# Transformer block with rotary attention and expert-choice mixture-of-experts layer

A Trainium2 kernel in raw Bass, and a series of changes to it. Each change is traced through the code, then its result is given.

The kernel walks over eight blocks of rows. For each block `b` the engines run their own `attend`, in which the tensor engine computes scores and weighted values, the scalar engine takes the exponentials into three rotating `probs` buffers, and the vector engine copies `o_ps` out. In the cycles of one block the vector, pool and tensor engines also normalise and project the next block and finish the previous one, through job tables such as `NEXT_JOBS` and `PREV_JOBS`. The sync engine moves parts, stacks and sums through DRAM, and after the last block a loop over `E * UNITS` runs the expert layer. Hand-placed semaphores order everything, including vector instructions among themselves.

## The inputs

The reference program's inputs, by name, type and shape:

~~~text
L0_attn_x: float32 [8, 1024, 256]
L0_attn_ln_w: float32 [256]
L0_attn_ln_b: float32 [256]
L0_attn_Wq: float32 [256, 256]
L0_attn_bq: float32 [256]
L0_attn_Wk: float32 [256, 256]
L0_attn_bk: float32 [256]
L0_attn_Wv: float32 [256, 256]
L0_attn_bv: float32 [256]
L0_attn_Wo: float32 [256, 256]
L0_attn_bo: float32 [256]
L0_ffn_gate_w: float32 [256, 8]
L0_ffn_Wg: float32 [8, 256, 512]
L0_ffn_Wu: float32 [8, 256, 512]
L0_ffn_Wd: float32 [8, 512, 256]
~~~

## The kernel

This version passes the check below. Parts that the changes do not touch are left out, as marked.

~~~python
import itertools
from contextlib import ExitStack
import concourse.bass as bass
import numpy as np
from concourse import mybir
ACT = mybir.ActivationFunctionType
ALU = mybir.AluOpType
AX_X = mybir.AxisListType.X
F32 = mybir.dt.float32
F32R = mybir.dt.float32r
BF16 = mybir.dt.bfloat16
U32 = mybir.dt.uint32
P = 128
LN_EPS = 1e-5
NHEAD = 16
NEXPERT = 8
DMA = 16
HPG = 4
KEYS_W = 32
NPART = 2
LANE = 64
LANES = P // LANE
NPAIR = HPG // LANES
RING = 3
PROBS = 3
KEPT = 3
SCORE_LIMIT = 78.0
VALUE_LIMIT = 20.0
class Tally:
    def __init__(self, sem, per):
        self.sem, self.per, self.base, self.count, self.limit = sem, per, 0, 0, per
    def start(self, n, spans=1):
        self.base, self.count, self.limit = n * self.per, 0, spans * self.per
# ... lines 34 to 37 left out
    def skip(self, eng, n):
        eng.sem_inc(self.sem, n)
        self.count += n
# ... lines 41 to 45 left out
    def end(self):
        assert self.count == self.limit, (self.count, self.limit)
def build(nc, x, ln_w, ln_b, wq_t, wk_t, wv_t, wo_t, bq, bk, bv, bo, gate_w, wg, wu, wd,
          cos, sin, ident, row0, heads, out):
    T, D = x.shape
    NB = 8
    S = T // NB
    TT = S // P
    DC = D // P
    HALF = S // 2
    HT = HALF // P
    HD = D // NHEAD
    HR = HD // 2
    NG = NHEAD // HPG
    KT = S // P
    STEPS = NG * 2 * KT
    ROWS = 3 * HD
    SHIFT = ROWS
    FULL = ROWS + NPART
    SCALE = float(HD) ** -0.5
    E = NEXPERT
    CAP = 2 * S // E
    BE = NB * E
    LISTS = 2 * BE
    F = wg.shape[2]
    FC = F // P
    q_dram = nc.dram_tensor("q_parts", (NB, NPART, 2, HR, NHEAD, S), F32).ap()
    k_dram = nc.dram_tensor("k_parts", (NB, NPART, 2, HR, NHEAD, S), F32).ap()
    shift_dram = nc.dram_tensor("shift_parts", (NB, NG, NPART, HPG * KT, P), F32).ap()
    o_dram = nc.dram_tensor("o_sums", (NB, 2, NG, HPG, 2, HD, HALF), F32).ap()
    rec_dram = nc.dram_tensor("den_recs", (NB, 2, NHEAD, HALF), F32).ap()
    xn_dram = nc.dram_tensor("xn_rows", (T, D), F32).ap()
    outer = ExitStack()
    with outer:
        def sem(name):
            return outer.enter_context(nc.semaphore(name))
        def keep(name, shape, dt):
            return outer.enter_context(nc.sbuf_tensor(name, shape, dt))
# ... lines 84 to 90 left out
def program(nc, ctx, g):
# ... lines 92 to 94 left out
    SLOTS = 4 * P
    ST = SLOTS // P
    HALVES = CAP // P
    UNITS = NB * HALVES // ST
    COLS = NB * HALVES
    GATE, UP, DOWN = range(3)
    WEIGHTS = 3
# ... lines 102 to 105 left out
    def sb(name, shape, dt=F32):
        return ctx.enter_context(nc.sbuf_tensor(name, shape, dt))
    def ps(name, shape):
        return ctx.enter_context(nc.psum_tensor(name, shape, F32))
    def sem(name):
        return ctx.enter_context(nc.semaphore(name))
    w_hi = [sb(f"w_hi{i}", [P, DC, D], F32R) for i in range(4)]
    w_lo = [sb(f"w_lo{i}", [P, DC, D], F32R) for i in range(4)]
    WQ, WK, WV, WO = range(4)
# ... lines 115 to 124 left out
    bound = sb("bound", [1, NB])
    xin, xn, z = (sb(n, [P, HT, D]) for n in ("xin", "xn", "z"))
    stats = sb("stats", [P, HT, 6])
    mv1, mv2 = sb("mv1", [P, HT, 2]), sb("mv2", [P, HT, 2])
    ve1, ve2 = sb("ve1", [P, HT]), sb("ve2", [P, HT])
    rstd1, rstd2 = sb("rstd1", [P, HT]), sb("rstd2", [P, HT])
    grown, offset = sb("grown", [P, KEPT, TT]), sb("offset", [P, KEPT, TT])
    xnT = sb("xnT", [P, DC, HALF])
    znT = sb("znT", [P, DC, HALF])
    zn_hi, zn_lo = sb("zn_hi", [P, DC, S], F32R), sb("zn_lo", [P, DC, S], F32R)
    lg_max, lg_sum, lg_rec = (sb(n, [P, HT]) for n in ("lg_max", "lg_sum", "lg_rec"))
    lg, lg_exp = sb("lg", [P, HT, E]), sb("lg_exp", [P, HT, E])
    gate_sum = sb("gate_sum", [P, E])
    moments_of = sb("moments_of", [P, 2, HT])
    moments = stats[:, 0:2, 0:HT]
    qk = sb("qk", [P, 4, HALF])
    rot = sb("rot", [P, 4, HALF])
    square = [sb(f"square{i}", [P, HALF], BF16) for i in range(4)]
    parts = [sb(f"parts{i}", [P, NPART, 2, HALF], F32R) for i in range(2)]
    v_sb = sb("v_sb", [P, KT, D])
    q_stack = [sb(f"q_stack{i}", [P, NPAIR, S], F32R) for i in range(2)]
    k_stack = [sb(f"k_stack{i}", [P, NPAIR, S], F32R) for i in range(2)]
    v_ones = [sb(f"v_ones{i}", [P, KT, HPG, KEYS_W]) for i in range(2)]
    probs = [sb(f"probs{i}", [P, HPG, HALF]) for i in range(PROBS)]
    row_max = sb("row_max", [P, HPG * KT])
    neg_max = sb("neg_max", [HPG * KT, P])
# ... lines 151 to 157 left out
    top_scores = znT[0:LISTS, 0, :]
    gate_wide = base[:, :, :].rearrange("p t (d e) -> p (t d) e", e=E)
    late_x, late_xn = (probs[1][:, i:i + 2, :].rearrange("p i (t n) -> p (i t) n", n=D) for i in (0, 2))
    late_z = probs[2][:, 0:2, :].rearrange("p i (t n) -> p (i t) n", n=D)
    score = [ps(f"score{i}", [P, 2, HALF]) for i in range(RING)]
    o_ps = ps("o_ps", [P, HALF])
    side = ps("side", [P, HALF])
    def wide(half):
        return half.rearrange("p (c n) -> p c n", c=DC)
    def tall(half):
        return half.rearrange("p (f n) -> p f n", f=FC)
# ... lines 169 to 173 left out
    w_raw = [xin[:, :, :].rearrange("p (c a) n -> p c (a n)", c=DC),
             xn[:, :, :].rearrange("p (c a) n -> p c (a n)", c=DC), z[:, :, :]]
    low_part = parts[0][:, :, :, :].rearrange("p k a n -> p k (a n)")
    we_hi = [[wide(zn_hi[:, 0, :]), wide(zn_hi[:, 1, :]), tall(zn_lo[:, 0, :])],
             [wide(q_stack[0][:, 0, :]), wide(q_stack[0][:, 1, :]), tall(q_stack[1][:, 0, :])]]
    we_lo = [[wide(zn_lo[:, 1, :]), wide(low_part[:, 0, :]), tall(low_part[:, 1, :])],
# ... lines 180 to 188 left out
    def rows_ps(t):
        return (d_ps[0], d_ps[1], g_ps[(FC - 1) % 2], u_ps[(FC - 1) % 2])[t][:, 0:D]
# ... lines 191 to 237 left out
    HPC = P // HD
    QUARTERS = S // (2 * P)
    CONSTS, TABLES = 9, 4
    CYCLES, PAIRS = STEPS // 2, STEPS * NPAIR
    GROUP_PAIRS = PAIRS // NG
    assert (NB * PAIRS - 1) % RING == 0
    FIRST_JOBS = (("x", 0, 0), ("x", 0, 1), ("z", 0, 0), ("z", 0, 1), ("logits", 0), ("qk", 0, 0), ("qk", 0, 1),
# ... lines 245 to 247 left out
    NEXT_JOBS = {4: ("z", 0, 0), 5: ("z", 0, 1), 6: ("logits", 0),
                 7: ("qk", 0, 0), 8: ("qk", 0, 1), 10: ("qk", 0, 2), 12: ("qk", 0, 3), 14: ("z", 1, 0), 16: ("z", 1, 1), 17: ("logits", 1), 18: ("square", 0),
                 19: ("qk", 1, 0), 20: ("qk", 1, 1), 21: ("qk", 1, 2), 22: ("qk", 1, 3),
                 24: ("v", 0), 25: ("v", 1), 26: ("v", 2), 27: ("v", 3), 28: ("square", 1), 29: ("peak",)}
    SECOND_JOBS = {c + (c < 9): job for c, job in NEXT_JOBS.items()}
    PREV_JOBS = {9: ("wo", 0), 15: ("wo", 1), 23: ("wo", 2), 30: ("wo", 3)}
    LAST_JOBS = {0: ("top",), 9: ("wo", 0), 15: ("wo", 1), 23: ("wo", 2), 27: ("lists",), 30: ("wo", 3)}
    LONG_JOBS = ("qk", "v", "wo")
    END_JOBS = (("wo", 0), ("wo", 1), ("wo", 2), ("wo", 3))
    NFIRST, NNEXT = len(FIRST_JOBS), len(NEXT_JOBS) + len(PREV_JOBS)
    class Jobs:
        def __init__(self, base, by_cycle, order=None):
            self.base, self.by_cycle = base, by_cycle
# ... lines 261 to 268 left out
    def jobs_of(b):
        if isinstance(b, int) and b == 0:
            return Jobs(NFIRST, SECOND_JOBS)
        base = b * NNEXT + (NFIRST + len(NEXT_JOBS) - NNEXT)
        if isinstance(b, int) and b == NB - 1:
            return Jobs(base, LAST_JOBS)
        return Jobs(base, {**NEXT_JOBS, **PREV_JOBS})
    def by_act(job):
        return job[0] in ("x", "z", "qk")
# ... lines 278 to 282 left out
    NACT = sum(by_act(job) for job in FIRST_JOBS)
    last_jobs = jobs_of(NB - 1)
    end_jobs = Jobs(last_jobs.base + len(LAST_JOBS), None, END_JOBS)
    def jobs_drained(n, job):
        return (first_jobs if n == 0 else jobs_of(n - 1)).drained(job)
    def first_raw(th, k):
        return qk[:, k, :] if th == 0 else (rec, num)[k // 2][:, k % 2, :]
    FIRST_BANKS = tuple(score[i][:, w, :] for i in range(RING) for w in range(2)) + (o_ps[:, :], side[:, :])
    LISTS_CYCLE = 26
    LOW_CYCLE = (28, 29, 30)
    END_BANKS = {("wo", q): (q // 2, q % 2) for q in range(QUARTERS)}
    ROUTER_CYCLE = (9, 19)
    SPLIT_CYCLE, LAST_SPLIT_CYCLE = (7, 8, 17, 18), (7, 8, 14, 18)
    LIMIT = (SCORE_LIMIT / SCALE) ** 2
    LIMIT_BITS = int(np.float32(LIMIT).view(np.int32))
    PARTS_DMA = 2 * DMA
    STACK_DMA = 4 * LANES * DMA
    SHIFT_DMA = LANES * DMA
    O_DMA = (HPG + 1) * DMA
    TOP_OPS = 3 * CAP // 8
    TOPS_OF_CYCLE = (0, 5, 5, 5, 4, 4, 4, 0, 0, 4, 4, 5, 5, 5, 0, 3, 5, 4, 0, 4, 5, 5, 5, 5, 4, 4, 2, 0, 0, 0, 0, 0)
    TOPS_DONE = (0, *itertools.accumulate(TOPS_OF_CYCLE))
    assert TOPS_DONE[LISTS_CYCLE + 1] == TOP_OPS and len(TOPS_OF_CYCLE) == CYCLES
    def ring_of(b, p):
        return (b * PAIRS + p + 1) % RING
    def probs_of(b, s):
        return (b * STEPS + s) % PROBS
    raw_weights = [probs[0][:, i, :].rearrange("p (c n) -> p c n", c=DC) for i in range(4)]
    def need(eng, s, value):
        if not isinstance(value, int) or value > 0:
            eng.wait_ge(s, value)
    def hold(eng, s, value):
        need(eng, s, value)
        if not isinstance(value, int):
            eng.sem_inc(passed, 1)
    def scores_wide(eng, b):
# ... lines 319 to 321 left out
    def passes_on(eng, *counts):
        for s, n in counts:
            eng.sem_inc(s, n)
    block = ctx.enter_context(nc.Block())
    @block.sync
    def _(sp):
        consts = ((ident_sb[:, :], g["ident"]),
                  (lnw_sb[:, :], g["ln_w"]),
                  (lnb_sb[:, :], g["ln_b"]),
                  (gate_sb[:, :, 0:E], g["gate_w"].rearrange("(c p) e -> p c e", p=P)),
                  (bq_sb[:, :], g["bq"]),
                  (bk_sb[:, :], g["bk"]),
                  (heads_sb[:, :], g["heads"]),
                  (row0_sb[0:BE, :], g["row0"]), (row0_sb[BE:LISTS, :], g["row0"]))
        tables = ((cos_sb[:, :], g["cos"]), (sin_sb[:, :], g["sin"]),
                  (bv_sb[:, :], g["bv"].partition_broadcast(P)),
                  (bo_sb[:, :], g["bo"].partition_broadcast(P)))
        assert len(consts) == CONSTS and len(tables) == TABLES
        sp.dma_start(xin[:, :, :], x[0:HALF, :].rearrange("(t p) n -> p t n", p=P)).then_inc(first_x_in, DMA)
        sp.wait_ge(gate_cleared, 1)
        for to, of in consts:
            sp.dma_start(to, of).then_inc(const_in, DMA)
        for to, of in tables:
            sp.dma_start(to, of).then_inc(table_in, DMA)
        sp.dma_start(gate_wide, g["gate_w"].partition_broadcast(P)).then_inc(gate_in, DMA)
        def load_stack(b, hg, th=None, which=(0, 1)):
            par = hg % 2
            cols = slice(0, S) if th is None else slice(th * HALF, (th + 1) * HALF)
            loaded = stack_in[par] if th is None else early_in if th == 0 else late_in[which[0]]
            for w in range(LANES):
                heads, row = slice(hg * HPG + w, (hg + 1) * HPG, LANES), w * LANE
                if 0 in which:
                    sp.dma_start(q_stack[par][row:row + 2 * HD, :, cols].bitcast(F32),
                                 q_dram[b, :, :, :, heads, cols].rearrange("p a i h n -> (p a i) h n"))\
                      .then_inc(loaded, DMA)
                    sp.dma_start(q_stack[par][row + 2 * HD:row + 3 * HD, :, cols].bitcast(F32),
                                 q_dram[b, 0, :, :, heads, cols].rearrange("a i h n -> (a i) h n"))\
                      .then_inc(loaded, DMA)
                if 1 in which:
                    sp.dma_start(k_stack[par][row:row + HD, :, cols].bitcast(F32),
                                 k_dram[b, 0, :, :, heads, cols].rearrange("a i h n -> (a i) h n"))\
                      .then_inc(loaded, DMA)
                    sp.dma_start(k_stack[par][row + HD:row + 3 * HD, :, cols].bitcast(F32),
                                 k_dram[b, :, :, :, heads, cols].rearrange("p a i h n -> (p a i) h n"))\
                      .then_inc(loaded, DMA)
        def store_part(n, th, src):
            dram, landed = (q_dram, k_dram)[src], part_out[src] if n == 0 else parts_out
            sp.dma_start(dram[n, :, :, :, :, th * HALF:(th + 1) * HALF].rearrange("p a i h n -> (i h) (p a) n"),
                         parts[src][:, :, :, :].bitcast(F32).rearrange("k p a n -> k (p a) n")).then_inc(landed, DMA)
# ... lines 371 to 374 left out
        def shift_rows(b, hg, wide):
            u = b * NG + hg
            with sp.If(wide):
                hold(sp, shift_ready, u + 1)
                sp.dma_start(shift_dram[b, hg].rearrange("c t n -> t c n"), shift[:, :, :].bitcast(F32))\
                  .then_inc(shift_out, DMA)
                hold(sp, shift_out, DMA * (u + 1))
                for w in range(LANES):
                    sp.dma_start(q_stack[hg % 2][w * LANE + SHIFT:w * LANE + FULL, :, :].bitcast(F32),
                                 shift_dram[b, hg].rearrange("c (i w t) n -> w c i (t n)", i=NPAIR, w=LANES)[w])\
                      .then_inc(shift_in, DMA)
            with sp.Else():
                passes_on(sp, (shift_out, DMA), (shift_in, SHIFT_DMA))
        def store_o(b, il):
            i = b * 2 * NG + il
            hold(sp, o_copied, i + 1)
            to, of = o_dram[b, il % 2, il // 2], o_sb[il % 2]
            sp.dma_start(to[:, 1, 0, :], of[HD:P:KEYS_W, :]).then_inc(o_out[il % 2], DMA)
            for j in range(HPG):
                sp.dma_start(to[j, 0, :, :], of[j * KEYS_W:j * KEYS_W + HD, :]).then_inc(o_out[il % 2], DMA)
        def load_den(d, qh):
            hold(sp, o_out[qh], O_DMA * NG * (d + 1))
            eighths = P // NHEAD
            sp.dma_start(den[:, :], o_dram[d, qh, :, :, 1, 0, :].rearrange("g j (c n) -> (g j) c n", c=eighths))\
              .then_inc(den_in, DMA)
        def load_num(d, qh):
            hold(sp, at_split, QUARTERS * d + 2 * qh)
            for c in range(DC):
                sp.dma_start(num[:, c, :], o_dram[d, qh, 2 * c:2 * c + 2, :, 0].rearrange("g j r n -> (g j) r n"))\
                  .then_inc(sums_in, DMA)
        def load_base(d):
            need(sp, gate_summed, 1)
            hold(sp, y_out, 2 * DMA * d)
            rows = x[bass.ds(d * S, S), :].rearrange("(t p) n -> p t n", p=P)
            sp.dma_start(base[:, :, :], rows).then_inc(base_in, DMA)
        def spread_rec(d, qh):
            hold(sp, den_done, 2 * d + qh + 1)
            sp.dma_start(rec_dram[d, qh].rearrange("h (c n) -> (h c) n", c=P // NHEAD), den_rec[:, :])\
              .then_inc(rec_out, DMA)
            hold(sp, rec_out, DMA * (2 * d + qh + 1))
            for c in range(DC):
                src = rec_dram[d, qh, c * HPC:(c + 1) * HPC].unsqueeze(1).to_broadcast([HPC, HD, HALF])
                sp.dma_start(rec[:, c, :], src).then_inc(sums_in, DMA)
        def store_y(d, hf, jobs):
            rows = out[bass.ds(d * S, S), :].rearrange("(t p) n -> p t n", p=P)
            hold(sp, side_free, jobs.done(("wo", 2 * hf + 1)))
            sp.dma_start(rows[:, hf * HT:(hf + 1) * HT, :], base[:, hf * HT:(hf + 1) * HT, :])\
              .then_inc(y_out, DMA)
        def first_stack(n):
            hold(sp, parts_out, (n + 1) * 2 * PARTS_DMA)
            load_stack(n, 0)
        def load_weights(e):
            for raw, dram in zip(w_raw, (wg, wu, wd)):
                sp.dma_start(raw, dram[e].rearrange("(c p) n -> p c n", p=P)).then_inc(w_in, DMA)
        def attend(b, nxt, prev):
            wide = scores_wide(sp, b)
            jobs = jobs_of(b)
            shift_rows(b, 0, wide)
            if prev is not None:
                store_o(prev, 2 * NG - 1)
                load_den(prev, 1)
            hold(sp, exp_done, b * PAIRS)
            load_stack(b, 1)
            if prev is not None:
                load_base(prev)
            store_o(b, 0)
            hold(sp, exp_done, b * PAIRS + GROUP_PAIRS)
            shift_rows(b, 1, wide)
            load_stack(b, 2)
            if prev is not None:
                load_num(prev, 1)
                spread_rec(prev, 1)
            store_o(b, 1)
            store_o(b, 2)
            if nxt is not None:
                store_parts(nxt, 0)
            else:
                sp.wait_ge(xn_out, 2 * DMA * NB)
                sp.wait_ge(side_free, jobs.base)
                load_weights(0)
            hold(sp, exp_done, b * PAIRS + 2 * GROUP_PAIRS)
            shift_rows(b, 2, wide)
            load_stack(b, 3)
            if prev is not None:
                store_y(prev, 0, jobs)
            store_o(b, 3)
            store_o(b, 4)
            hold(sp, exp_done, b * PAIRS + 3 * GROUP_PAIRS)
            shift_rows(b, 3, wide)
            store_o(b, 5)
            if nxt is not None:
                store_parts(nxt, 1)
                first_stack(nxt)
            store_o(b, 6)
            load_den(b, 0)
            load_num(b, 0)
            spread_rec(b, 0)
            if prev is not None:
                store_y(prev, 1, jobs)
        sp.wait_ge(ones_set, 4)
        for src, ready in enumerate((q_ready, parts_ready)):
            sp.wait_ge(ready, 1)
            store_part(0, 0, src)
        for src in range(2):
            sp.wait_ge(part_out[src], DMA)
            load_stack(0, 0, 0, (src,))
        for src, ready in ((1, parts_ready), (0, q_ready)):
            sp.wait_ge(ready, 2)
            store_part(0, 1, src)
            sp.wait_ge(part_out[src], 2 * DMA)
            load_stack(0, 0, 1, (src,))
        passes_on(sp, (parts_out, 2 * PARTS_DMA))
        attend(0, 1, None)
        for b in range(1, NB - 1):
            attend(b, b + 1, b - 1)
        attend(NB - 1, None, NB - 2)
        store_o(NB - 1, 2 * NG - 1)
        load_den(NB - 1, 1)
        load_base(NB - 1)
# ... lines 494 to 506 left out
    def _(pool):
        pool.memset(gate_sb[:, :, :], 0.0).then_inc(gate_cleared, 1)
        pool.dma_start(late_x, x[HALF:S, :].rearrange("(t p) n -> p t n", p=P)).then_inc(late_x_in, DMA)
        pool.memset(minus_half[:, :], -0.5).then_inc(const_set, 1)
        pool.memset(k_stack[1][:, :, :].bitcast(F32), 1.0).then_inc(ones_set, 1)
        pool.memset(q_stack[1][:, :, :].bitcast(F32), 0.0).then_inc(ones_set, 1)
        def load_x(n, th):
            hold(pool, xn_ready, 2 * n + th)
# ... lines 515 to 526 left out
        def store_xn(n, th):
            hold(pool, xn_ready, 2 * n + th + 1)
            out_rows = xn_dram[bass.ds(n * S + th * HALF, HALF), :].rearrange("(t p) n -> p t n", p=P)
            pool.dma_start(out_rows, late_xn if n == 0 and th == 1 else xn[:, :, :]).then_inc(xn_out, DMA)
        def set_v(b, hg):
            hold(pool, pv_done, (b * NG + hg - 1) * 2 * KT)
            if b == 0 and hg == 1:
                pool.wait_ge(const_set, 3)
            pool.tensor_copy(v_ones[hg % 2][:, :, :, 0:HD],
                             v_sb[:, :, hg * HPG * HD:(hg + 1) * HPG * HD]
# ... lines 537 to 561 left out
        def attend(b, nxt, prev):
            if nxt is not None:
                deviations(nxt, 0)
                load_x(nxt, 1)
                store_xn(nxt, 0)
            set_v(b, 1)
            if nxt is not None:
                deviations(nxt, 1)
                store_xn(nxt, 1)
            set_v(b, 2)
            if nxt is not None:
                squares(nxt, 0)
            set_v(b, 3)
            if nxt is not None:
                squares(nxt, 1)
                if nxt + 1 < NB:
                    load_x(nxt + 1, 0)
                hold(pool, side_free, jobs_of(b).done(("v", KT // 2 - 1)))
                set_v(nxt, 0)
# ... lines 581 to 595 left out
        pool.wait_ge(top_spread, 2)
        pool.wait_ge(side_free, last_jobs.done(("lists",)))
        gather(0)
        gather(1)
# ... lines 600 to 604 left out
    def _(act):
# ... lines 606 to 611 left out
        def turned(unit):
            for c in range(DC):
                act.wait_ge(xt_full, DC * unit + c + 1)
                act.copy(x_hi[:, c, :], xt_ps[c]).then_inc(x_high, 1)
# ... lines 616 to 618 left out
        def expert_unit(unit):
            e, bp = unit // UNITS, unit % UNITS
            for f in range(FC):
                act.wait_ge(gate_full, FC * unit + f + 1)
                act.activation(silu[f % 2], g_ps[f % 2], ACT.Silu).then_inc(silu_done, 1)
                if f > 0:
                    high(unit, f - 1)
            high(unit, FC - 1)
            if unit + 1 < E * UNITS:
                turned(unit + 1)
            if bp < WEIGHTS and e + 1 < E:
                high_weights(e + 1, bp)
        def attend(b, nxt, prev):
            for s in range(STEPS):
                at = b * STEPS + s
                need(act, pv_done, at - PROBS + 1)
                for i in range(NPAIR):
                    p = NPAIR * s + i
                    act.wait_ge(qk_done, b * PAIRS + p + 1)
                    act.activation(probs[probs_of(b, s)][:, 2 * i:2 * i + 2, :], score[ring_of(b, p)][:, :, :], ACT.Exp,
                                   scale=SCALE).then_inc(exp_done, 1)
                for th in range(2):
                    if nxt is not None and s == 2 * ROUTER_CYCLE[th] + 1:
                        router(nxt, th)
# ... lines 643 to 647 left out
        def first_turned(bank, job):
# ... lines 649 to 651 left out
            else:
# ... lines 653 to 656 left out
                if c == DC - 1:
                    act.wait_ge(*first_jobs.drained(job))
                    act.copy(zn_hi[:, :, th * HALF:(th + 1) * HALF], znT[:, :, :]).then_inc(zn_high, 1)
        def first_qk(bank, th, k):
            bias = (bq_sb, bk_sb)[k // 2][:, k % 2:k % 2 + 1]
# ... lines 662 to 699 left out
    def _(pe):
# ... lines 701 to 707 left out
        def logits(bank, jobs, th):
            pe.wait_ge(*jobs.drained(("z" if jobs is not first_jobs else "x", th, DC - 1)))
            for c in range(DC):
                for t in range(HT):
# ... lines 712 to 722 left out
        def project_v(bank, n, pair):
            pe.wait_ge(zn_ready, 1 if n == 0 and pair < KT // 4 else 2 * n + 2)
            for t2 in range(2):
                t = 2 * pair + t2
# ... lines 727 to 827 left out
        def weigh(b, s):
# ... lines 829 to 831 left out
            if s % (2 * KT) == 0:
                pe.wait_ge(v_ones_ready, b * NG + (s // (2 * KT) + 1))
            pe.wait_ge(exp_done, b * PAIRS + (NPAIR * s + NPAIR))
            for j in range(HPG):
# ... lines 836 to 843 left out
        def attend(b, nxt, prev):
            wide = scores_wide(pe, b)
            jobs = jobs_of(b)
            for c in range(CYCLES):
                if c % KT == 0:
                    hg = c // KT
                    if b == 0 and hg == 0:
                        pe.wait_ge(early_in, STACK_DMA)
                    else:
                        pe.wait_ge(stack_in[hg % 2], (b * (NG // 2) + hg // 2 + hg % 2) * STACK_DMA)
                    with pe.If(wide):
                        if b == 0 and hg == 0:
                            pe.wait_ge(late_in[1], STACK_DMA // 2)
                            pe.wait_ge(late_in[0], STACK_DMA // 2)
                        maxima(b, hg, b * STEPS + 2 * c)
                    with pe.Else():
                        passes_on(pe, (max_full, HPG * KT), (max_turned, 1))
                scores(b, 2 * c)
                grouped = c in jobs.by_cycle and jobs.by_cycle[c][0] in LONG_JOBS
                weigh_past(b, 2 * c - 2, prev)
                if grouped:
                    weigh_past(b, 2 * c - 1, prev)
                scores(b, 2 * c + 1)
                if not grouped:
                    weigh_past(b, 2 * c - 1, prev)
                if c in jobs.by_cycle:
                    job = jobs.by_cycle[c]
                    pe.wait_ge(side_free, jobs.before(job))
                    run_job(jobs, job, nxt, prev, side[:, :])
# ... lines 873 to 889 left out
        def turn(unit):
            pe.wait_ge(gathered[unit % 2], ST * DMA * (unit // 2 + 1))
            for c in range(DC):
                need(pe, x_split, DC * unit + c - 1)
                if unit in (2, 3):
                    pe.wait_ge(side_free, end_jobs.done(("wo", 2 * (unit - 2) + c)))
                for t in range(ST):
                    last = pe.transpose(xt_ps[c][:, t * P:(t + 1) * P], xs[unit % 2][:, t, c * P:(c + 1) * P], ident_sb[:, :])
# ... lines 898 to 932 left out
        for unit in range(E * UNITS):
# ... lines 934 to 938 left out
            if unit == 0:
                pe.wait_ge(o_copied, NB * 2 * NG)
                pe.wait_ge(side_free, end_jobs.base)
            down(unit)
# ... lines 943 to 947 left out
    def _(dve):
        def stats_of(n, src, mv, done):
            for t in range(HT):
                last = dve.bn_stats(stats[:, t, :], src[:, t, :])
            dve_n.mark(last)
            dve_n.settle(dve, hold)
            for t in range(HT):
                last = dve.bn_aggr(mv[:, t, :], stats[:, t, :])
            last.then_inc(done, 1)
        def scaled(to, src, mv, rstd, ready=None):
            for t in range(HT):
                last = dve.tensor_scalar(to[:, t, :], src[:, t, :], mv[:, t, 0:1], rstd[:, t:t + 1],
                                         ALU.subtract, ALU.mult)
            last.then_inc(ready, 1)
        def norm1(n, th):
            u = 2 * n + th
            dve_n.start(u)
            if u == 1:
                dve.wait_ge(late_x_in, DMA)
                dve.wait_ge(stats2_done, 1)
            elif u == 0:
                dve.wait_ge(first_x_in, DMA)
            else:
                dve.wait_ge(x_in, DMA * (u - 1))
            stats_of(n, late_x if u == 1 else xin, mv1, stats1_done)
        def norm2(n, th):
            u = 2 * n + th
            dve.wait_ge(rstd1_done, u + 1)
            kept = (slice(None), n % KEPT, slice(th * HT, (th + 1) * HT))
            dve.tensor_scalar(grown[kept], rstd1[:, :], 1.0, None, ALU.add)
            dve.scalar_tensor_tensor(offset[kept], mv1[:, :, 0], -1.0, rstd1[:, :], ALU.mult, ALU.mult)
            if u > 1:
                dve.wait_ge(xn_out, DMA * u)
            to, of = (late_xn, late_x) if u == 1 else (xn, xin)
            scaled(to, of, mv1, rstd1, xn_ready)
            dve.wait_ge(xn_ready, u + 1)
            stats_of(n, to, mv2, stats2_done)
            dve_n.end()
        def turn_moments(u):
            dve.tensor_copy(moments[:, 0, :], mv2[:, :, 0])
            dve.reciprocal(moments[:, 1, :], rstd2[:, :]).then_inc(moments_set, 1)
            dve.wait_ge(moments_set, u + 1)
            need(dve, moments_used, u)
            for s in range(HT):
                for t in range(HT):
                    last = dve.tensor_copy(moments_of[t * KEYS_W:(t + 1) * KEYS_W, :, s],
                                           moments[s * KEYS_W:(s + 1) * KEYS_W, :, t])
            last.then_inc(moments_turned, 1)
        def norm3(n, th):
            dve.wait_ge(rstd2_done, 2 * n + th + 1)
            if n > 0:
                turn_moments(2 * (n - 1) + th)
            if n == 0 and th == 1:
                scaled(late_z, late_xn, mv2, rstd2, z_ready)
            else:
                scaled(z, xn, mv2, rstd2, z_ready)
        def sum_gate():
            dve.wait_ge(gate_in, DMA)
            dve.tensor_reduce(gate_sum[:, :], gate_wide.rearrange("p d e -> p e d"), AX_X, ALU.add)\
               .then_inc(gate_summed, 1)
        def turned_z(bank, n, th, c, drained):
            if c == 0:
                need(dve, lg_ready, 2 * n + th)
            dve.tensor_copy(xnT[:, c, :], bank[:, :])
            dve.tensor_scalar(znT[:, c, :], bank[:, :], lnw_sb[:, c:c + 1], lnb_sb[:, c:c + 1],
                              ALU.mult, ALU.add).then_inc(side_free, 1)
            if c == DC - 1:
                cols = slice(th * HALF, (th + 1) * HALF)
                dve_a.start(2 * n + th)
                dve.wait_ge(*drained)
                dve_a.mark(dve.tensor_copy(zn_hi[:, :, cols], znT[:, :, :]))
                dve_a.settle(dve)
                low_z(th)
        def low_z(th):
            cols = slice(th * HALF, (th + 1) * HALF)
            dve.tensor_tensor(zn_lo[:, :, cols], znT[:, :, :], zn_hi[:, :, cols], ALU.subtract)\
               .then_inc(zn_ready, 1)
        def logits(bank, n, th):
# ... lines 1026 to 1030 left out
            if n > 0:
                u = 2 * (n - 1) + th
                dve.wait_ge(moments_turned, u + 1)
                mean, spread = (moments_of[:, k, :].unsqueeze(2).to_broadcast([P, HT, E]) for k in range(2))
                dve.tensor_tensor(lg[:, :, :], mean, gate_sum[:, :].unsqueeze(1).to_broadcast([P, HT, E]), ALU.mult)
# ... lines 1036 to 1043 left out
        def affinities(n, th):
            u = 2 * n + th
            dve.wait_ge(lg_exped, u + 1)
            dve_a.mark(dve.tensor_reduce(lg_sum[:, :], lg_exp[:, :, :], AX_X, ALU.add))
            dve_a.settle(dve)
            dve_a.mark(dve.reciprocal(lg_rec[:, :], lg_sum[:, :]))
            dve_a.settle(dve)
            for t in range(HT):
                last = dve.tensor_scalar(affinity[:, t, th, bass.ds(n * E, E)], lg_exp[:, t, :],
                                         lg_rec[:, t:t + 1], None, ALU.mult)
            last.then_inc(aff_done, 1)
# ... lines 1055 to 1058 left out
        def products(jobs, th, s):
# ... lines 1060 to 1064 left out
            dve_a.mark(last)
        def first_products(th, s):
            cols = slice(th * HALF, (th + 1) * HALF)
            copied = {(0, 0): 0, (0, 1): 2, (1, 1): 4, (1, 0): 6}[th, s]
            a, b = first_raw(th, 2 * s), first_raw(th, 2 * s + 1)
            dve.wait_ge(qk_copied, copied + 1)
            dve.tensor_tensor(rot[:, 0, :], a, cos_sb[:, cols], ALU.mult)
            dve.tensor_tensor(rot[:, 2, :], a, sin_sb[:, cols], ALU.mult)
            dve.wait_ge(qk_copied, copied + 2)
            dve.tensor_tensor(rot[:, 1, :], b, sin_sb[:, cols], ALU.mult)
            dve_a.mark(dve.tensor_tensor(rot[:, 3, :], b, cos_sb[:, cols], ALU.mult))
        def rotary(s, n=None):
            dve_a.settle(dve)
            dve.tensor_tensor(qk[:, 2 * s, :], rot[:, 0, :], rot[:, 1, :], ALU.subtract)
            last = dve.tensor_tensor(qk[:, 2 * s + 1, :], rot[:, 2, :], rot[:, 3, :], ALU.add)
            if s == 1:
                last.then_inc(rotated, 1)
            elif n == 0:
                last.then_inc(half_turned, 1)
            else:
                dve_a.mark(last)
# ... lines 1086 to 1088 left out
        def value_peak(jobs):
            dve.wait_ge(*jobs.drained(("v", KT // 2 - 1)))
            dve.tensor_reduce(peaks[:, 2:3], v_sb[:, :, :].rearrange("p t d -> p (t d)"), AX_X,
                              ALU.max, apply_absolute_value=True).then_inc(v_peaked, 1)
# ... lines 1093 to 1109 left out
        def split(n, th, s):
# ... lines 1111 to 1122 left out
            else:
                last.then_inc(parts_ready, 1)
                dve_a.end()
        def first_low(th, s):
            if (th, s) == (1, 0):
                dve.wait_ge(part_out[0], DMA)
                dve.wait_ge(half_turned, 2)
                dve_a.mark(dve.tensor_copy(parts[0][:, 0, :, :], qk[:, 0:2, :]))
                dve_a.settle(dve)
            else:
                dve.wait_ge(parts_high, th + s + 1)
            dve.tensor_tensor(parts[s][:, 1, :, :], qk[:, 2 * s:2 * s + 2, :], parts[s][:, 0, :, :], ALU.subtract)\
               .then_inc((q_ready, parts_ready)[s], 1)
# ... lines 1136 to 1165 left out
        def merge_lists(bank):
# ... lines 1167 to 1180 left out
            for half in range(HALVES):
                dve.tensor_tensor(rows_all[:, :, :, half].rearrange("p e b -> p b e"),
                                  first_rows[:, half, :].rearrange("p (b e) -> p b e", e=E),
                                  rows_of[1][:, half, :].rearrange("p (b e) -> p b e", e=E), ALU.add)\
                   .then_inc((top_spread, side_free)[half], 1)
        def first_cast(m):
            dve.wait_ge(w_in, WEIGHTS * DMA)
            dve.tensor_copy(we_hi[0][m], w_raw[m]).then_inc(w_high, 1)
        def low_weights(e, m):
            dve.wait_ge(w_high, WEIGHTS * e + m + 1)
            dve.tensor_tensor(we_lo[e % 2][m], w_raw[m], we_hi[e % 2][m], ALU.subtract).then_inc(w_split, 1)
        def turned(unit):
            for c in range(DC):
                dve.wait_ge(x_high, DC * unit + c + 1)
                dve.tensor_tensor(x_lo[:, c, :], xt_ps[c], x_hi[:, c, :], ALU.subtract).then_inc(x_split, 1)
# ... lines 1196 to 1226 left out
        def take(jobs, job, n, d, bank):
# ... lines 1228 to 1245 left out
            else:
                affinities_in(bank)
        def copy_o(b, il):
            i = b * 2 * NG + il
            dve.wait_ge(pv_done, (i + 1) * KT)
            need(dve, o_out[il % 2], (b * NG + il // 2) * O_DMA)
            dve.tensor_copy(o_sb[il % 2][:, :], o_ps[:, :]).then_inc(o_copied, 1)
# ... lines 1253 to 1272 left out
        def maxima(b, hg):
# ... lines 1274 to 1279 left out
            dve.wait_ge(max_turned, u + 1)
            need(dve, shift_out, DMA * u)
            dve_b.mark(dve.tensor_scalar(neg_max[:, :], score[0][0:n, 0, 0:P], -1.0, None, ALU.mult))
            dve_b.settle(dve)
# ... lines 1284 to 1287 left out
        def take_top(op):
            eight = slice(8 * (op // 3), 8 * (op // 3) + 8)
            if op == 0:
                dve.wait_ge(side_free, last_jobs.done(("top",)))
                dve_t.start(0)
            else:
# ... lines 1294 to 1300 left out
        def attend(b, nxt, prev):
            wide = scores_wide(dve, b)
            jobs = jobs_of(b)
            for c in range(CYCLES):
                if c % KT == 0:
                    with dve.If(wide):
                        maxima(b, c // KT)
                    with dve.Else():
                        passes_on(dve, (max_free, HPG * KT), (dve_b.sem, dve_b.per), (shift_ready, 1))
                if nxt is not None and c == 0:
                    norm1(nxt, 0)
                    norm2(nxt, 0)
                if c % 4 == 0 and c > 0:
                    copy_o(b, c // 4 - 1)
                elif c == 0 and prev is not None:
                    copy_o(prev, 2 * NG - 1)
                if prev is None and c == 4:
                    sum_gate()
                if prev is not None:
                    splits = LAST_SPLIT_CYCLE if nxt is None else SPLIT_CYCLE
                    if c in splits:
                        quarter_split(prev, splits.index(c))
                    if c == 7:
                        invert(prev, 1)
                if nxt is not None:
                    if c == 6:
                        norm1(nxt, 1)
                    elif c == 9:
                        norm2(nxt, 1)
                    elif c in (1, 10):
                        norm3(nxt, c // 10)
                    elif c in (13, 21):
                        affinities(nxt, c // 21)
                    elif c == 28:
                        value_peak(jobs)
                    if c in (11, 21):
                        products(jobs, c // 21, 0)
                    elif c in (12, 22):
# ... lines 1339 to 1347 left out
                else:
                    for op in range(TOPS_DONE[c], TOPS_DONE[c + 1]):
                        take_top(op)
                    if c == LISTS_CYCLE:
                        order_lists()
                if c == 30:
                    invert(b, 0)
                if c in jobs.by_cycle:
                    take(jobs, jobs.by_cycle[c], nxt, prev, side[:, :])
                if nxt is None and c in LOW_CYCLE:
                    if c == LOW_CYCLE[0]:
                        dve.wait_ge(parts_out, NB * 2 * PARTS_DMA)
                    first_cast(LOW_CYCLE.index(c))
                    low_weights(0, LOW_CYCLE.index(c))
        dve.memset(peaks[:, :], 0.0).then_inc(zeros_set, 1)
        dve.memset(terms[:, :], 0.0).then_inc(zeros_set, 1)
        dve.memset(k_stack[0][:, :, :].bitcast(F32), 1.0).then_inc(ones_set, 1)
        def first(*job):
            take(first_jobs, job, 0, None, FIRST_BANKS[first_jobs.offset[job] % len(FIRST_BANKS)])
        def first_weights(pair):
            dve.wait_ge(weights_high, 2 * pair + 2)
            for i in range(2 * pair, 2 * pair + 2):
                last = dve.tensor_tensor(w_lo[i][:, :, :], raw_weights[i], w_hi[i][:, :, :], ALU.subtract)
            last.then_inc(weights_split, 1)
        def first_low_z(th):
            dve.wait_ge(zn_high, th + 1)
            low_z(th)
        norm1(0, 0)
        dve.memset(q_stack[0][:, :, :].bitcast(F32), 0.0).then_inc(ones_set, 1)
        norm2(0, 0)
        norm1(0, 1)
        norm3(0, 0)
        dve.memset(v_ones[0][:, :, :, :], 1.0).then_inc(const_set, 1)
        first_weights(0)
        norm2(0, 1)
        dve.wait_ge(zeros_set, 2)
        dve_a.start(0, 2)
        first_low_z(0)
        first_weights(1)
        norm3(0, 1)
        dve.wait_ge(const_in, CONSTS * DMA)
        dve.tensor_copy(heads_bf[:, :], heads_sb[:, :]).then_inc(heads_set, 1)
        first("logits", 0)
        dve.wait_ge(table_in, TABLES * DMA)
        first_products(0, 0)
        rotary(0, 0)
        affinities(0, 0)
        first_low_z(1)
        first_low(0, 0)
        first("v", 0)
        dve.wait_ge(half_turned, 1)
        first_products(0, 1)
        rotary(1, 0)
        first("v", 1)
        first("square", 0)
        dve.wait_ge(rotated, 1)
        first_low(0, 1)
        first_products(1, 1)
        dve.wait_ge(parts_ready, 1)
        rotary(1, 0)
        first("v", 2)
        first("v", 3)
        value_peak(first_jobs)
        first_low(1, 1)
        first("square", 1)
        first("logits", 1)
        first("peak")
        dve.wait_ge(act_free, NACT)
        passes_on(dve, (side_free, NACT))
        dve.wait_ge(rotated, 2)
        first_products(1, 0)
        dve.wait_ge(q_ready, 1)
        rotary(0, 0)
        first_low(1, 0)
        dve.memset(v_ones[1][:, :, :, :], 1.0).then_inc(const_set, 1)
        affinities(0, 1)
        dve_a.skip(dve, 2 * dve_a.per - dve_a.count)
        dve_a.end()
        attend(0, 1, None)
        for b in range(1, NB - 1):
            attend(b, b + 1, b - 1)
        attend(NB - 1, None, NB - 2)
        turned(0)
        copy_o(NB - 1, 2 * NG - 1)
        for unit in range(E * UNITS):
            expert_unit(unit)
def kernel(**inputs):
    import numpy as np
    import concourse.bacc as bacc
    from concourse.bass_utils import run_bass_kernel_spmd as run
    x = np.ascontiguousarray(inputs["L0_attn_x"])
    NB, S, D = x.shape
    HD = D // NHEAD
# ... lines 1441 to 1443 left out
    def columns(v):
        return v.reshape(-1, P).T
    arrays = {
# ... lines 1447 to 1451 left out
        "bv": inputs["L0_attn_bv"], "bo": inputs["L0_attn_bo"],
        "gate_w": inputs["L0_ffn_gate_w"],
        "wg": inputs["L0_ffn_Wg"], "wu": inputs["L0_ffn_Wu"], "wd": inputs["L0_ffn_Wd"],
        "cos": np.repeat(np.cos(angle).T, NHEAD, axis=0), "sin": np.repeat(np.sin(angle).T, NHEAD, axis=0),
# ... lines 1456 to 1461 left out
    args = {k: nc.dram_tensor(f"in_{k}", v.shape, mybir.dt.from_np(v.dtype), kind="ExternalInput").ap()
            for k, v in arrays.items()}
    out = nc.dram_tensor("out_0", (NB * S, D), F32, kind="ExternalOutput").ap()
# ... lines 1465 to 1468 left out
~~~

## The check

Each version is built for the chip and then run in the instruction-level simulator with its race detector on. The run must end, and the outputs must be finite and agree with the reference within bounds. A version can fail by a data race (a PSUM bank conflict among them), a semaphore race, a deadlock, NaN or inf, wrong values, a read of memory that it has not written, or a refusal by the build. The simulator fills memory that was never written with NaN and refuses most reads of bytes that still belong to an earlier tile.

## Change 1, to the kernel above

~~~diff
--- before.py
+++ after.py
@@ -288,6 +288,7 @@
     def first_raw(th, k):
         return qk[:, k, :] if th == 0 else (rec, num)[k // 2][:, k % 2, :]
     FIRST_BANKS = tuple(score[i][:, w, :] for i in range(RING) for w in range(2)) + (o_ps[:, :], side[:, :])
+    WEIGHT_CYCLE = (20, 21, 22)
     LISTS_CYCLE = 26
     LOW_CYCLE = (28, 29, 30)
     END_BANKS = {("wo", q): (q // 2, q % 2) for q in range(QUARTERS)}
@@ -343,7 +344,6 @@
             sp.dma_start(to, of).then_inc(const_in, DMA)
         for to, of in tables:
             sp.dma_start(to, of).then_inc(table_in, DMA)
-        sp.dma_start(gate_wide, g["gate_w"].partition_broadcast(P)).then_inc(gate_in, DMA)
         def load_stack(b, hg, th=None, which=(0, 1)):
             par = hg % 2
             cols = slice(0, S) if th is None else slice(th * HALF, (th + 1) * HALF)
@@ -403,7 +403,6 @@
                 sp.dma_start(num[:, c, :], o_dram[d, qh, 2 * c:2 * c + 2, :, 0].rearrange("g j r n -> (g j) r n"))\
                   .then_inc(sums_in, DMA)
         def load_base(d):
-            need(sp, gate_summed, 1)
             hold(sp, y_out, 2 * DMA * d)
             rows = x[bass.ds(d * S, S), :].rearrange("(t p) n -> p t n", p=P)
             sp.dma_start(base[:, :, :], rows).then_inc(base_in, DMA)
@@ -440,10 +439,10 @@
             store_o(b, 0)
             hold(sp, exp_done, b * PAIRS + GROUP_PAIRS)
             shift_rows(b, 1, wide)
-            load_stack(b, 2)
             if prev is not None:
                 load_num(prev, 1)
                 spread_rec(prev, 1)
+            load_stack(b, 2)
             store_o(b, 1)
             store_o(b, 2)
             if nxt is not None:
~~~

The change adds the constant `WEIGHT_CYCLE`, removes the `gate_wide` load and the `gate_summed` wait in `load_base`, and places `load_stack(b, 2)` after `load_num` and `spread_rec`. Two things are to be checked: whether the `at_split` and `den_done` holds can be met before the tensor engine needs `load_stack(b, 2)`, and whether `gate_in` reaches `DMA` for `sum_gate`.

The moved `load_stack(b, 2)` now stands behind `load_num(prev, 1)` and `spread_rec(prev, 1)`, which exist only under `if prev is not None`. In block 0 `prev` is None, so the order there is unchanged. In later blocks `invert(prev, 1)` is called in cycle 7 and the first two `quarter_split` calls in cycles 7 and 8, while the tensor engine asks for the third head group in cycle 16. This move does not stop block 0.

`gate_in` had one producer, the `gate_wide` load, and the diff removes it. `sum_gate` is still called in cycle 4 of block 0 and starts with `dve.wait_ge(gate_in, DMA)`: it needs 16 and the count stays 0. The wait stands ahead of the read of `base`, so the vector engine halts before it touches the unloaded weights.

Behind it stand the `take` of the `z` jobs, which raises `side_free`, and `norm1(1, 1)`. The tensor engine waits on `side_free` before its jobs and stops, so `exp_done` cannot reach the 32 that the sync engine awaits. Nothing left can raise `gate_in`: the kernel deadlocks.

Verdict: it deadlocks.

Result: the version deadlocked.

~~~text
DeadlockException: Deadlock detected!
simulate(): machine quiescent with 12 timeline(s) still parked — deadlock:
  The program has branches, so an instruction said to be still to come may never run.
  Core 0: DVE is stuck at I-21843 (TensorReduce, kernel.py:1005): gate_in (Sem128) is 0 and must be >= 16. Nothing found on this core adds to it.
  Core 0: PL is stuck at I-1533 (TensorScalarPtr, kernel.py:522): stats1_done (Sem143) is 3 and must be >= 4. DVE I-21857 (BNStatsAggregate, kernel.py:954) would add 1, but comes 11 instructions after I-21843, where DVE is stuck; 12 more instructions would add to it.
[cut]
~~~

## Change 2, to the kernel above

~~~diff
--- before.py
+++ after.py
@@ -131,7 +131,6 @@
     grown, offset = sb("grown", [P, KEPT, TT]), sb("offset", [P, KEPT, TT])
     xnT = sb("xnT", [P, DC, HALF])
     znT = sb("znT", [P, DC, HALF])
-    zn_hi, zn_lo = sb("zn_hi", [P, DC, S], F32R), sb("zn_lo", [P, DC, S], F32R)
     lg_max, lg_sum, lg_rec = (sb(n, [P, HT]) for n in ("lg_max", "lg_sum", "lg_rec"))
     lg, lg_exp = sb("lg", [P, HT, E]), sb("lg_exp", [P, HT, E])
     gate_sum = sb("gate_sum", [P, E])
@@ -140,8 +139,9 @@
     qk = sb("qk", [P, 4, HALF])
     rot = sb("rot", [P, 4, HALF])
     square = [sb(f"square{i}", [P, HALF], BF16) for i in range(4)]
+    v_sb = sb("v_sb", [P, KT, D])
+    zn_hi, zn_lo = sb("zn_hi", [P, DC, S], F32R), sb("zn_lo", [P, DC, S], F32R)
     parts = [sb(f"parts{i}", [P, NPART, 2, HALF], F32R) for i in range(2)]
-    v_sb = sb("v_sb", [P, KT, D])
     q_stack = [sb(f"q_stack{i}", [P, NPAIR, S], F32R) for i in range(2)]
     k_stack = [sb(f"k_stack{i}", [P, NPAIR, S], F32R) for i in range(2)]
     v_ones = [sb(f"v_ones{i}", [P, KT, HPG, KEYS_W]) for i in range(2)]
@@ -251,7 +251,7 @@
                  24: ("v", 0), 25: ("v", 1), 26: ("v", 2), 27: ("v", 3), 28: ("square", 1), 29: ("peak",)}
     SECOND_JOBS = {c + (c < 9): job for c, job in NEXT_JOBS.items()}
     PREV_JOBS = {9: ("wo", 0), 15: ("wo", 1), 23: ("wo", 2), 30: ("wo", 3)}
-    LAST_JOBS = {0: ("top",), 9: ("wo", 0), 15: ("wo", 1), 23: ("wo", 2), 27: ("lists",), 30: ("wo", 3)}
+    LAST_JOBS = {0: ("top",), 9: ("wo", 0), 15: ("wo", 1), 23: ("wo", 2), 28: ("lists",), 30: ("wo", 3)}
     LONG_JOBS = ("qk", "v", "wo")
     END_JOBS = (("wo", 0), ("wo", 1), ("wo", 2), ("wo", 3))
     NFIRST, NNEXT = len(FIRST_JOBS), len(NEXT_JOBS) + len(PREV_JOBS)
@@ -300,7 +300,7 @@
     SHIFT_DMA = LANES * DMA
     O_DMA = (HPG + 1) * DMA
     TOP_OPS = 3 * CAP // 8
-    TOPS_OF_CYCLE = (0, 5, 5, 5, 4, 4, 4, 0, 0, 4, 4, 5, 5, 5, 0, 3, 5, 4, 0, 4, 5, 5, 5, 5, 4, 4, 2, 0, 0, 0, 0, 0)
+    TOPS_OF_CYCLE = (0, 5, 5, 5, 4, 4, 4, 0, 0, 4, 4, 5, 5, 5, 0, 3, 5, 4, 0, 4, 5, 5, 4, 3, 4, 5, 4, 0, 0, 0, 0, 0)
     TOPS_DONE = (0, *itertools.accumulate(TOPS_OF_CYCLE))
     assert TOPS_DONE[LISTS_CYCLE + 1] == TOP_OPS and len(TOPS_OF_CYCLE) == CYCLES
     def ring_of(b, p):
@@ -980,6 +980,9 @@
                 dve.wait_ge(xn_out, DMA * u)
             to, of = (late_xn, late_x) if u == 1 else (xn, xin)
             scaled(to, of, mv1, rstd1, xn_ready)
+        def stats2(n, th):
+            u = 2 * n + th
+            to = late_xn if u == 1 else xn
             dve.wait_ge(xn_ready, u + 1)
             stats_of(n, to, mv2, stats2_done)
             dve_n.end()
@@ -1310,9 +1313,12 @@
                 if nxt is not None and c == 0:
                     norm1(nxt, 0)
                     norm2(nxt, 0)
+                    if prev is not None:
+                        copy_o(prev, 2 * NG - 1)
+                    stats2(nxt, 0)
                 if c % 4 == 0 and c > 0:
                     copy_o(b, c // 4 - 1)
-                elif c == 0 and prev is not None:
+                elif c == 0 and nxt is None:
                     copy_o(prev, 2 * NG - 1)
                 if prev is None and c == 4:
                     sum_gate()
@@ -1327,6 +1333,7 @@
                         norm1(nxt, 1)
                     elif c == 9:
                         norm2(nxt, 1)
+                        stats2(nxt, 1)
                     elif c in (1, 10):
                         norm3(nxt, c // 10)
                     elif c in (13, 21):
@@ -1375,11 +1382,13 @@
         norm1(0, 0)
         dve.memset(q_stack[0][:, :, :].bitcast(F32), 0.0).then_inc(ones_set, 1)
         norm2(0, 0)
+        stats2(0, 0)
         norm1(0, 1)
         norm3(0, 0)
         dve.memset(v_ones[0][:, :, :, :], 1.0).then_inc(const_set, 1)
         first_weights(0)
         norm2(0, 1)
+        stats2(0, 1)
         dve.wait_ge(zeros_set, 2)
         dve_a.start(0, 2)
         first_low_z(0)
~~~

The change reorders the `zn_hi`, `zn_lo` and `v_sb` allocations, re-times the top-score operations and the `lists` job, splits `stats2` from `norm2`, and puts a `copy_o` between them. Two things are to be checked: whether every `norm2` is followed by its `stats2` before `stats` is reused, and whether `copy_o(prev, 2 * NG - 1)` runs exactly once per block before `o_ps` is rewritten.

At startup `stats2(0, 0)` directly follows `norm2(0, 0)`, and `stats2(0, 1)` follows `norm2(0, 1)`. In `attend` the pairs stand in cycles 0 and 9. The next `norm1` comes in cycle 6 or in the next block's cycle 0, so each `dve_n.start` meets its `dve_n.end`. Only `copy_o` stands in between, and it touches `o_ps` and `o_sb`. `turn_moments`, which writes `stats` through `moments`, stays in `norm3`, behind `rstd2_done`. No user of `stats` slips between a pair.

In blocks 1 to 6 both `nxt` and `prev` exist: the new call runs and `elif c == 0 and nxt is None` is false. In block 7 only the `elif` runs; block 0 has no `prev`. With seven calls in cycles 4 to 28 of each of the eight blocks and one after the loop, there are 56 + 7 + 1 = 64, which `NB * 2 * NG` expects. The call needs `pv_done` for the previous block, which the tensor engine raises by `weigh_past` in its cycle 0 without `stats2`.

The new split sums to 96 by cycle 26, equal to `TOP_OPS`, and `lists` follows in cycle 28.

Verdict: it passes the check.

Result: the version passed the check.

## Change 3, on top of change 2

~~~diff
--- before.py
+++ after.py
@@ -251,7 +251,7 @@
                  24: ("v", 0), 25: ("v", 1), 26: ("v", 2), 27: ("v", 3), 28: ("square", 1), 29: ("peak",)}
     SECOND_JOBS = {c + (c < 9): job for c, job in NEXT_JOBS.items()}
     PREV_JOBS = {9: ("wo", 0), 15: ("wo", 1), 23: ("wo", 2), 30: ("wo", 3)}
-    LAST_JOBS = {0: ("top",), 9: ("wo", 0), 15: ("wo", 1), 23: ("wo", 2), 28: ("lists",), 30: ("wo", 3)}
+    LAST_JOBS = {0: ("top",), 9: ("wo", 0), 15: ("wo", 1), 23: ("wo", 2), 27: ("lists",), 30: ("wo", 3)}
     LONG_JOBS = ("qk", "v", "wo")
     END_JOBS = (("wo", 0), ("wo", 1), ("wo", 2), ("wo", 3))
     NFIRST, NNEXT = len(FIRST_JOBS), len(NEXT_JOBS) + len(PREV_JOBS)
@@ -288,7 +288,7 @@
     def first_raw(th, k):
         return qk[:, k, :] if th == 0 else (rec, num)[k // 2][:, k % 2, :]
     FIRST_BANKS = tuple(score[i][:, w, :] for i in range(RING) for w in range(2)) + (o_ps[:, :], side[:, :])
-    LISTS_CYCLE = 26
+    LISTS_CYCLE = 25
     LOW_CYCLE = (28, 29, 30)
     END_BANKS = {("wo", q): (q // 2, q % 2) for q in range(QUARTERS)}
     ROUTER_CYCLE = (9, 19)
@@ -300,7 +300,7 @@
     SHIFT_DMA = LANES * DMA
     O_DMA = (HPG + 1) * DMA
     TOP_OPS = 3 * CAP // 8
-    TOPS_OF_CYCLE = (0, 5, 5, 5, 4, 4, 4, 0, 0, 4, 4, 5, 5, 5, 0, 3, 5, 4, 0, 4, 5, 5, 4, 3, 4, 5, 4, 0, 0, 0, 0, 0)
+    TOPS_OF_CYCLE = (0, 5, 5, 6, 4, 4, 4, 2, 0, 4, 4, 6, 5, 5, 0, 4, 5, 4, 0, 5, 5, 5, 4, 3, 4, 3, 0, 0, 0, 0, 0, 0)
     TOPS_DONE = (0, *itertools.accumulate(TOPS_OF_CYCLE))
     assert TOPS_DONE[LISTS_CYCLE + 1] == TOP_OPS and len(TOPS_OF_CYCLE) == CYCLES
     def ring_of(b, p):
@@ -343,7 +343,6 @@
             sp.dma_start(to, of).then_inc(const_in, DMA)
         for to, of in tables:
             sp.dma_start(to, of).then_inc(table_in, DMA)
-        sp.dma_start(gate_wide, g["gate_w"].partition_broadcast(P)).then_inc(gate_in, DMA)
         def load_stack(b, hg, th=None, which=(0, 1)):
             par = hg % 2
             cols = slice(0, S) if th is None else slice(th * HALF, (th + 1) * HALF)
@@ -483,6 +482,7 @@
             store_part(0, 1, src)
             sp.wait_ge(part_out[src], 2 * DMA)
             load_stack(0, 0, 1, (src,))
+        sp.dma_start(gate_wide, g["gate_w"].partition_broadcast(P)).then_inc(gate_in, DMA)
         passes_on(sp, (parts_out, 2 * PARTS_DMA))
         attend(0, 1, None)
         for b in range(1, NB - 1):
@@ -962,6 +962,8 @@
         def norm1(n, th):
             u = 2 * n + th
             dve_n.start(u)
+            if n > 0:
+                need(dve, moments_turned, u - 2)
             if u == 1:
                 dve.wait_ge(late_x_in, DMA)
                 dve.wait_ge(stats2_done, 1)
@@ -998,8 +1000,6 @@
             last.then_inc(moments_turned, 1)
         def norm3(n, th):
             dve.wait_ge(rstd2_done, 2 * n + th + 1)
-            if n > 0:
-                turn_moments(2 * (n - 1) + th)
             if n == 0 and th == 1:
                 scaled(late_z, late_xn, mv2, rstd2, z_ready)
             else:
@@ -1320,7 +1320,9 @@
                     copy_o(b, c // 4 - 1)
                 elif c == 0 and nxt is None:
                     copy_o(prev, 2 * NG - 1)
-                if prev is None and c == 4:
+                if nxt is not None and c == 4:
+                    turn_moments(2 * (nxt - 1))
+                if prev is None and c == 5:
                     sum_gate()
                 if prev is not None:
                     splits = LAST_SPLIT_CYCLE if nxt is None else SPLIT_CYCLE
@@ -1336,6 +1338,8 @@
                         stats2(nxt, 1)
                     elif c in (1, 10):
                         norm3(nxt, c // 10)
+                        if c == 10:
+                            turn_moments(2 * (nxt - 1) + 1)
                     elif c in (13, 21):
                         affinities(nxt, c // 21)
                     elif c == 28:
@@ -1380,15 +1384,11 @@
             dve.wait_ge(zn_high, th + 1)
             low_z(th)
         norm1(0, 0)
-        dve.memset(q_stack[0][:, :, :].bitcast(F32), 0.0).then_inc(ones_set, 1)
         norm2(0, 0)
-        stats2(0, 0)
         norm1(0, 1)
         norm3(0, 0)
-        dve.memset(v_ones[0][:, :, :, :], 1.0).then_inc(const_set, 1)
         first_weights(0)
         norm2(0, 1)
-        stats2(0, 1)
         dve.wait_ge(zeros_set, 2)
         dve_a.start(0, 2)
         first_low_z(0)
@@ -1403,21 +1403,21 @@
         affinities(0, 0)
         first_low_z(1)
         first_low(0, 0)
-        first("v", 0)
         dve.wait_ge(half_turned, 1)
         first_products(0, 1)
         rotary(1, 0)
-        first("v", 1)
         first("square", 0)
         dve.wait_ge(rotated, 1)
+        first_products(1, 1)
         first_low(0, 1)
-        first_products(1, 1)
         dve.wait_ge(parts_ready, 1)
         rotary(1, 0)
+        first("v", 0)
+        first("v", 1)
+        first_low(1, 1)
         first("v", 2)
         first("v", 3)
         value_peak(first_jobs)
-        first_low(1, 1)
         first("square", 1)
         first("logits", 1)
         first("peak")
@@ -1428,7 +1428,6 @@
         dve.wait_ge(q_ready, 1)
         rotary(0, 0)
         first_low(1, 0)
-        dve.memset(v_ones[1][:, :, :, :], 1.0).then_inc(const_set, 1)
         affinities(0, 1)
         dve_a.skip(dve, 2 * dve_a.per - dve_a.count)
         dve_a.end()
@@ -1436,8 +1435,8 @@
         for b in range(1, NB - 1):
             attend(b, b + 1, b - 1)
         attend(NB - 1, None, NB - 2)
+        copy_o(NB - 1, 2 * NG - 1)
         turned(0)
-        copy_o(NB - 1, 2 * NG - 1)
         for unit in range(E * UNITS):
             expert_unit(unit)
 def kernel(**inputs):
~~~

The change moves `turn_moments` and the `gate_wide` load, adds a `moments_turned` wait to `norm1`, drops the startup `stats2` calls and three memsets, and reorders startup and ending work. Two things are to be checked: whether `stats2_done` reaches 1 for `norm1(0, 1)`, and whether `ones_set` reaches 4 for the sync engine with `q_stack[0]` and `v_ones` initialised.

`stats2_done` is raised only inside `stats2`, by `stats_of(n, to, mv2, stats2_done)`; `norm2` ends with `scaled`. The startup now runs `norm1(0, 0)`, `norm2(0, 0)`, `norm1(0, 1)`. In the last call `u` is 1, so the vector engine executes `dve.wait_ge(stats2_done, 1)` while the count is 0. The next `stats2` in its own program is `stats2(nxt, 0)` in cycle 0 of `attend(0, 1, None)`, behind this wait. The vector engine waits for an increment that only it can make later.

`ones_set` gets two increments from the pool engine, for `k_stack[1]` and `q_stack[1]`, and one from the vector engine, for `k_stack[0]`. That is 3 against `sp.wait_ge(ones_set, 4)`, a second fault; `q_stack[0]` and both `v_ones` also lose their memsets.

The vector engine's stop does not depend on that one: the `xin` load is issued ahead of the sync engine's wait, so `norm1(0, 0)` proceeds. Every `first_low`, which raises `q_ready` and `parts_ready`, stands behind `norm1(0, 1)`. No engine can free another: the kernel deadlocks.

Verdict: it deadlocks.

Result: the version deadlocked.

~~~text
DeadlockException: Deadlock detected!
simulate(): machine quiescent with 67 timeline(s) still parked — deadlock:
  core 0 I-1507: parked on SemWait { wait: SyncWait { sync_type: semaphore, id: 144, ant_name: Some("stats2_done"), wait_mode: sem_ge_imm, wait_value: Some(1), wait_reg: None }, receive_overhead_ns: 35 }
  core 0 I-1509: parked on DeviceAcquire { device: Engine { engine: Pool, component: WAIT_STAGE }, role: OTHER, parts: DeviceParts { mask: 65535, mode: 0 } }
  core 0 I-1511: parked on DeviceAcquire { device: Engine { engine: Pool, component: WAIT_STAGE }, role: OTHER, parts: DeviceParts { mask: 65535, mode: 0 } }
  core 0 I-1513: parked on DeviceAcquire { device: Engine { engine: Pool, component: WAIT_STAGE }, role: OTHER, parts: DeviceParts { mask: 65535, mode: 0 } }
[cut]
~~~

## Change 4, on top of change 2

~~~diff
--- before.py
+++ after.py
@@ -251,7 +251,7 @@
                  24: ("v", 0), 25: ("v", 1), 26: ("v", 2), 27: ("v", 3), 28: ("square", 1), 29: ("peak",)}
     SECOND_JOBS = {c + (c < 9): job for c, job in NEXT_JOBS.items()}
     PREV_JOBS = {9: ("wo", 0), 15: ("wo", 1), 23: ("wo", 2), 30: ("wo", 3)}
-    LAST_JOBS = {0: ("top",), 9: ("wo", 0), 15: ("wo", 1), 23: ("wo", 2), 28: ("lists",), 30: ("wo", 3)}
+    LAST_JOBS = {0: ("top",), 9: ("wo", 0), 15: ("wo", 1), 23: ("wo", 2), 27: ("lists",), 30: ("wo", 3)}
     LONG_JOBS = ("qk", "v", "wo")
     END_JOBS = (("wo", 0), ("wo", 1), ("wo", 2), ("wo", 3))
     NFIRST, NNEXT = len(FIRST_JOBS), len(NEXT_JOBS) + len(PREV_JOBS)
@@ -288,7 +288,7 @@
     def first_raw(th, k):
         return qk[:, k, :] if th == 0 else (rec, num)[k // 2][:, k % 2, :]
     FIRST_BANKS = tuple(score[i][:, w, :] for i in range(RING) for w in range(2)) + (o_ps[:, :], side[:, :])
-    LISTS_CYCLE = 26
+    LISTS_CYCLE = 25
     LOW_CYCLE = (28, 29, 30)
     END_BANKS = {("wo", q): (q // 2, q % 2) for q in range(QUARTERS)}
     ROUTER_CYCLE = (9, 19)
@@ -300,7 +300,7 @@
     SHIFT_DMA = LANES * DMA
     O_DMA = (HPG + 1) * DMA
     TOP_OPS = 3 * CAP // 8
-    TOPS_OF_CYCLE = (0, 5, 5, 5, 4, 4, 4, 0, 0, 4, 4, 5, 5, 5, 0, 3, 5, 4, 0, 4, 5, 5, 4, 3, 4, 5, 4, 0, 0, 0, 0, 0)
+    TOPS_OF_CYCLE = (0, 5, 5, 6, 4, 4, 4, 2, 0, 4, 4, 6, 5, 5, 0, 4, 5, 4, 0, 5, 5, 5, 4, 3, 4, 3, 0, 0, 0, 0, 0, 0)
     TOPS_DONE = (0, *itertools.accumulate(TOPS_OF_CYCLE))
     assert TOPS_DONE[LISTS_CYCLE + 1] == TOP_OPS and len(TOPS_OF_CYCLE) == CYCLES
     def ring_of(b, p):
@@ -343,7 +343,6 @@
             sp.dma_start(to, of).then_inc(const_in, DMA)
         for to, of in tables:
             sp.dma_start(to, of).then_inc(table_in, DMA)
-        sp.dma_start(gate_wide, g["gate_w"].partition_broadcast(P)).then_inc(gate_in, DMA)
         def load_stack(b, hg, th=None, which=(0, 1)):
             par = hg % 2
             cols = slice(0, S) if th is None else slice(th * HALF, (th + 1) * HALF)
@@ -483,6 +482,7 @@
             store_part(0, 1, src)
             sp.wait_ge(part_out[src], 2 * DMA)
             load_stack(0, 0, 1, (src,))
+        sp.dma_start(gate_wide, g["gate_w"].partition_broadcast(P)).then_inc(gate_in, DMA)
         passes_on(sp, (parts_out, 2 * PARTS_DMA))
         attend(0, 1, None)
         for b in range(1, NB - 1):
@@ -962,6 +962,8 @@
         def norm1(n, th):
             u = 2 * n + th
             dve_n.start(u)
+            if n > 0:
+                need(dve, moments_turned, u - 2)
             if u == 1:
                 dve.wait_ge(late_x_in, DMA)
                 dve.wait_ge(stats2_done, 1)
@@ -998,8 +1000,6 @@
             last.then_inc(moments_turned, 1)
         def norm3(n, th):
             dve.wait_ge(rstd2_done, 2 * n + th + 1)
-            if n > 0:
-                turn_moments(2 * (n - 1) + th)
             if n == 0 and th == 1:
                 scaled(late_z, late_xn, mv2, rstd2, z_ready)
             else:
@@ -1320,7 +1320,9 @@
                     copy_o(b, c // 4 - 1)
                 elif c == 0 and nxt is None:
                     copy_o(prev, 2 * NG - 1)
-                if prev is None and c == 4:
+                if nxt is not None and c == 4:
+                    turn_moments(2 * (nxt - 1))
+                if prev is None and c == 5:
                     sum_gate()
                 if prev is not None:
                     splits = LAST_SPLIT_CYCLE if nxt is None else SPLIT_CYCLE
@@ -1336,6 +1338,8 @@
                         stats2(nxt, 1)
                     elif c in (1, 10):
                         norm3(nxt, c // 10)
+                        if c == 10:
+                            turn_moments(2 * (nxt - 1) + 1)
                     elif c in (13, 21):
                         affinities(nxt, c // 21)
                     elif c == 28:
~~~

The change re-times the top-score operations and `lists` job, issues the `gate_wide` load later, moves `turn_moments` from `norm3` to cycles 4 and 10, and adds a `moments_turned` wait to `norm1`. Two things are to be checked: whether `norm1`'s count `u - 2` covers every read of `moments` before `stats` is rewritten, and whether `gate_sum` is complete before `logits` uses it and `load_base` overwrites `base`.

`turn_moments` raises `moments_turned` once, on its last copy. For `nxt` it runs in cycle 4 and, after `norm3(nxt, 1)`, in cycle 10. Before `norm1(n, 0)`, in cycle 0 of block `n - 1`, `2 * (n - 1)` calls stand in the queue; before `norm1(n, 1)`, in cycle 6, one more. Both equal `u - 2`: 0 for `norm1(1, 0)`, 1 for `norm1(1, 1)`, 2 for `norm1(2, 0)`. The wait therefore covers every earlier read of `moments`, and its increments all stand ahead of it. `turn_moments` itself writes `stats` only after `norm3` of the same half has waited for `rstd2_done`.

The `gate_wide` load follows waits on `parts_ready` and `q_ready` at 2, raised by `first_low` calls that precede the vector engine's `attend`. `sum_gate` waits for `gate_in` in cycle 5; the first `logits` with `n > 0` is in cycle 7, behind `norm1(1, 1)` and its `dve_n.settle` on a later instruction. `load_base` first runs in block 1, after `need(sp, gate_summed, 1)`.

The new split reaches 96, equal to `TOP_OPS`, by cycle 25, and `lists` follows in cycle 27.

Verdict: it passes the check.

Result: the version passed the check.
